# A change to a kernel

A Trainium2 kernel in raw Bass. Each change is traced through the code before it is run; then its result is given, and at the end why.

## The inputs

From the reference program:

~~~python
kernel_name = 'mk_perceiver_d1_seqx_r8_30aa33'
~~~

The reference program's inputs, by name, type and shape:

~~~text
x: float32 [32, 64, 128]
ctx_1024: float32 [32, 1601, 128]
_lenS2: int32 [32]
L0_xattn_Wq: float32 [128, 1024]
L0_xattn_Wk: float32 [128, 1024]
L0_xattn_Wv: float32 [128, 1024]
L0_xattn_Wo: float32 [1024, 128]
L0_xattn_q_norm_w: float32 [64]
L0_xattn_k_norm_w: float32 [64]
L0_attn_w_qkv: float32 [128, 3072]
L0_attn_w_out: float32 [1024, 128]
L0_ffn_w_gate: float32 [384, 128]
L0_ffn_w_up: float32 [384, 128]
L0_ffn_w_down: float32 [128, 384]
~~~

## The kernel

This version passes the check below. Parts that the changes do not touch are left out, as marked.

~~~python
from contextlib import ExitStack
import concourse.bass as bass
from concourse import mybir
F32 = mybir.dt.float32
F32R = mybir.dt.float32r
I32 = mybir.dt.int32
ALU = mybir.AluOpType
ACT = mybir.ActivationFunctionType
AX_X = mybir.AxisListType.X
P = 128
B, L, D = 32, 64, 128
S = 1601
H, HD = 16, 64
HL = H * L
HALF = 512
PAIRS = H // 2
TILES = B * L // P
NC = (S + P - 1) // P
LAST = S - (NC - 1) * P
FF = 384
QBLOCK = 32
EPS = 1e-5
MASKED = -1e30
QMAX = 32767.0
WMAX = 7.0
TINY = 1e-12
ROUND = 12582912.0
EXP_LN = "natural_log_exp_and_others"
def rows_of(c):
    return P if c < NC - 1 else LAST
def bc(ap, shape):
    return ap.unsqueeze(2).to_broadcast(shape)
class Turns:
    def __init__(self, sem, slots, per=1):
        self.sem, self.slots, self.per = sem, slots, per
    def start(self, eng):
        eng.sem_inc(self.sem, self.slots * self.per)
    def ended(self, t, steps=None):
        return (t + self.slots) * self.per + (self.per if steps is None else steps)
    def reusable(self, t):
        return t * self.per + self.per
def newton(dve, v, y, t, out, done, base):
    dve.tensor_tensor(t, y, y, ALU.mult).then_inc(done, 1)
    dve.wait_ge(done, base + 1)
    dve.scalar_tensor_tensor(out=t, in0=t, scalar=-0.5, in1=v, op0=ALU.mult, op1=ALU.mult).then_inc(done, 1)
    dve.wait_ge(done, base + 2)
    dve.scalar_tensor_tensor(out=out, in0=t, scalar=1.5, in1=y, op0=ALU.add, op1=ALU.mult).then_inc(done, 1)
def skewed(eng, tiles, ahead, now):
    ahead(0, 0)
    with eng.Fori(0, tiles // 2 - 1) as i:
        for s in range(2):
            ahead(i * 2 + s + 1, 1 - s)
            now(i * 2 + s, s)
    ahead(tiles - 1, 1)
    now(tiles - 2, 0)
    now(tiles - 1, 1)
# ... lines 57 to 59 left out
    first = 8 * (k // 2) + k % 2
# ... lines 61 to 63 left out
def prepare(nc, sem, keep, x, Wq, Wk, q_norm_w, k_norm_w, lens, qs1, qs2):
    ident, mask = keep
    with ExitStack() as ctx:
        def sb(name, shape, dt=F32):
            return ctx.enter_context(nc.sbuf_tensor(name, shape, dt))
        def ps(name, shape):
            return ctx.enter_context(nc.psum_tensor(name, shape, F32))
# ... lines 71 to 73 left out
        stat = sb("p_stat", [P, 6, TILES])
# ... lines 75 to 92 left out
        bank = [ps(f"p_bank{i}", [P, HALF]) for i in range(8)]
        x_in, w_in, consts = sem("p_x_in"), sem("p_w_in"), sem("p_consts")
# ... lines 95 to 109 left out
        stored = [Turns(sem(f"p_stored{s}"), 1, 32) for s in range(2)]
        block = ctx.enter_context(nc.Block())
        @block.sync
        def _(sp):
            sp.dma_start(xall[:, :].rearrange("p (t d) -> p t d", d=D),
                         x.rearrange("b l d -> (b l) d").rearrange("(t p) d -> p t d", p=P)).then_inc(x_in, 16)
            sp.dma_start(wk[:, :], Wk).then_inc(w_in, 16)
            sp.dma_start(wq[:, :], Wq).then_inc(w_in, 16)
            for half in range(2):
                rows = slice(half * HD, (half + 1) * HD)
                sp.dma_start(qkw[rows, 0:1], q_norm_w.rearrange("(p o) -> p o", o=1)).then_inc(w_in, 16)
                sp.dma_start(qkw[rows, 1:2], k_norm_w.rearrange("(p o) -> p o", o=1)).then_inc(w_in, 16)
            sp.dma_start(len_i[:, :], lens.rearrange("(o n) -> o n", o=1).to_broadcast([P, B])).then_inc(w_in, 16)
            for s in range(2):
                stored[s].start(sp)
            with sp.Fori(0, TILES // 2) as i:
                for s in range(2):
                    sp.wait_ge(lo_ready.sem, lo_ready.ended(i * 2 + s))
                    for part, dram in ((hi, qs1), (lo, qs2)):
                        sp.dma_start(dram[bass.ds(i * 4 + 2 * s, 2), :, :].rearrange("b d n -> d b n"),
                                     part[:, s, :].bitcast(F32).rearrange("p (b n) -> p b n", b=2)).then_inc(stored[s].sem, 16)
            for s in range(2):
                sp.wait_ge(stored[s].sem, stored[s].ended(TILES // 2 - 1))
        @block.gpsimd
        def _(pool):
            pool.memset(ident[:, :], 0.0).then_inc(consts, 1)
            pool.iota(row_i[:, :], [[P, NC]], base=0, channel_multiplier=1).then_inc(msk, 1)
            pool.wait_ge(consts, 1)
            pool.affine_select(out=ident[:, :], in_=ident[:, :], compare_op=ALU.not_equal, fill=1.0,
                               base=0, pattern=[[-1, P]], channel_multiplier=1).then_inc(consts, 1)
            pool.wait_ge(xn_ready, 1)
            with pool.Fori(0, TILES // 2) as i:
                for s in range(2):
                    t = i * 2 + s
                    pool.wait_ge(xt_ps.sem, xt_ps.reusable(t))
                    pool.tensor_copy(xslot[:, s, :], xn[:, bass.ds(t * D, D)]).then_inc(x_slot, 1)
        @block.scalar
        def _(act):
            act.preload_act_table_set(EXP_LN)
            act.wait_ge(ln, 6)
            act.activation(stat[:, 4, :], stat[:, 3, :], ACT.Ln).then_inc(ln_log, 1)
            act.wait_ge(ln_log, 1)
            act.activation(stat[:, 4, :], stat[:, 4, :], ACT.Exp, scale=-0.5).then_inc(ln_exp, 1)
            act.wait_ge(msk, 2)
            for half in range(2):
                act.wait_ge(wkt_ps, half + 1)
                act.activation(wkT[:, half * HALF:(half + 1) * HALF], bank[half][:, :], ACT.Copy,
                               scale=qkw[:, 2:3]).then_inc(wkt_ready, 1)
            q_sq.start(act)
            qt_ready.start(act)
            with act.Fori(0, TILES // 2) as i:
                for s in range(2):
                    t = i * 2 + s
                    for half in range(2):
                        act.wait_ge(q_ps.sem, q_ps.ended(t, half + 1))
                        act.activation(q[:, bass.ds(t * HL + half * HALF, HALF)], bank[2 * s + half][:, :],
                                       ACT.Copy).then_inc(q_saved, 1)
                        act.wait_ge(q_sum.sem, q_sum.reusable(t))
                        act.activation(sq[:, half * HALF:(half + 1) * HALF], bank[2 * s + half][:, :],
                                       ACT.Square).then_inc(q_sq.sem, 1)
            act.wait_ge(qv, 1)
            act.activation(qstat[:, 1, :], qstat[:, 0, :], ACT.Ln).then_inc(qlog, 1)
            act.wait_ge(qlog, 1)
            act.activation(qstat[:, 1, :], qstat[:, 1, :], ACT.Exp, scale=-0.5).then_inc(qexp, 1)
            def copy_qT(t, s):
                act.wait_ge(abs_ps.sem, abs_ps.reusable(t))
                for half in range(2):
                    act.wait_ge(qt_ps.sem, qt_ps.ended(t, half + 1))
                    act.activation(qT[:, s, half * HALF:(half + 1) * HALF], bank[half][:, :],
                                   ACT.Copy).then_inc(qt_ready.sem, 1)
            def high_parts(t, s):
                act.wait_ge(stored[s].sem, stored[s].reusable(turn_of(t, s)))
                for k in range(4):
                    act.wait_ge(abs_ps.sem, abs_ps.ended(t, k + 1))
                    act.activation(heads_of(hi, s, k), as_heads(bank[2 + k]), ACT.Copy).then_inc(hi_ready, 1)
            skewed(act, TILES, copy_qT, high_parts)
# ... lines 186 to 303 left out
LAG = 6
CREDIT = 2 * NC
# ... lines 306 to 319 left out
def cross_attention(nc, sem, keep, ctx_in, Wk, qs1, qs2, ut_out):
    ident, mask = keep
    RING, PRING = 4, 3
    G = HL // P
    UW = D + 1
    with ExitStack() as ctx:
        def sb(name, shape, dt=F32):
            return ctx.enter_context(nc.sbuf_tensor(name, shape, dt))
        def ps(name, shape):
            return ctx.enter_context(nc.psum_tensor(name, shape, F32))
# ... lines 330 to 356 left out
        wk_in, w_hi_ready, w_ready, ones_ready = sem("wk_in"), sem("w_hi_ready"), sem("w_ready"), sem("ones_ready")
# ... lines 358 to 367 left out
        logged = Turns(sem("logged"), CREDIT)
# ... lines 369 to 384 left out
        block = ctx.enter_context(nc.Block())
        def half(h):
            return slice(h * HALF, (h + 1) * HALF)
        def scores_at(p, c, at=0, width=HL):
            return t_sb[0:rows_of(c), bass.ds((p % 2) * (NC * HL) + (c * HL + at), width)]
        @block.sync
        def _(sp):
            def load_stage(p, c):
                s = slot_of(c, RING)
                sp.wait_ge(turned.sem, turned.ended(p * NC + c - back(c, RING)))
                sp.dma_start(stage[0:rows_of(c), s, :],
                             ctx_in[bass.ds(p, 1), c * P:c * P + rows_of(c), :].rearrange("b p d -> (b p) d")
                             ).then_inc(stage_in[s], 16)
            def load_q(p):
                for part, dram in ((q_hi, qs1), (q_lo, qs2)):
                    sp.dma_start(part[:, bass.ds((p % 2) * HL, HL)].bitcast(F32),
                                 dram[bass.ds(p, 1), :, :].rearrange("b d n -> (b d) n")).then_inc(q_in, 16)
            def step(p, c, on):
                if on.scores:
                    load_stage(p, c)
                if c == 5 and on.scores and not (isinstance(p, int) and p == B - 1):
                    sp.wait_ge(scored.sem, scored.ended(p * NC - 1))
                    sp.wait_ge(q_in, p * 32 + 32)
                    load_q(p + 1)
                if c == 9 and on.scores:
                    sp.wait_ge(valued.sem, valued.ended(p * NC - NC - 1))
                    if not isinstance(p, int) or p > 0:
                        sp.wait_ge(rows_in, p * 32)
                    dest = rows1[:, bass.ds((p % 2) * (NC * UW), NC * UW)].rearrange("p (c e) -> p c e", e=UW)
                    src = ctx_in[bass.ds(p, 1), :, :]
                    sp.dma_start(dest[:, 0:NC - 1, 0:D],
                                 src[:, 0:(NC - 1) * P, :].rearrange("b (c p) d -> p (b c) d", p=P)).then_inc(rows_in, 16)
                    sp.dma_start(dest[0:LAST, NC - 1, 0:D],
                                 src[:, (NC - 1) * P:S, :].rearrange("b p d -> (b p) d")).then_inc(rows_in, 16)
            sp.dma_start(u_sb[:, :], Wk).then_inc(wk_in, 16)
            load_q(0)
            each_step(sp, step)
            sp.wait_ge(ut_stored.sem, ut_stored.ended(B - 1))
        @block.gpsimd
        def _(pool):
            def pair(n, c):
                r = rows_of(c)
                pool.wait_ge(squared.sem, squared.ended(n))
                pool.wait_ge(summed.sem, summed.ended(n - 1))
                halves = squares[0:r, :].rearrange("p (h d) -> p h d", d=HD)
                pool.tensor_tensor(pairs[0:r, :].rearrange("p (h d) -> p h d", d=HD // 2),
                                   halves[:, :, 0:HD // 2], halves[:, :, HD // 2:HD], ALU.add
                                   ).then_inc(paired.sem, 1)
            def shift(b, m, c):
                r = rows_of(c)
                if c == 0:
                    pool.wait_ge(best_ready.sem, best_ready.ended(b))
                pool.wait_ge(valued.sem, valued.ended(m - back(c, PRING)))
                pool.tensor_tensor(probs[0:r, slot_of(c, PRING), :], scores_at(b, c),
                                   best_all[0:r, bass.ds((b % 2) * HL, HL)], ALU.subtract
                                   ).then_inc(shifted.sem, 1)
            def step(p, c, on):
                n = p * NC + c
                if on.shift:
                    shift(p - 1 if c + 1 >= LAG else p - 2, n + 1 - NC - LAG, (c + 1 - LAG) % NC)
                if on.next2:
                    pair(n + 2, (c + 2) % NC)
            for turns in (paired, shifted):
                turns.start(pool)
            pair(0, 0)
            pair(1, 1)
            each_step(pool, step)
# ... lines 452 to 697 left out
        self.eng, self.sem, self.n = eng, sem, 0
# ... lines 699 to 702 left out
def layernorm(link, dve, src, out, squares, stat, var_ready, inv_rough, done):
# ... lines 704 to 708 left out
    link(dve.tensor_reduce(stat[:, 2, :], squares, AX_X, ALU.add))
    dve.tensor_scalar(stat[:, 3, :], stat[:, 2, :], 1.0 / D, EPS, ALU.mult, ALU.add).then_inc(var_ready, 1)
    dve.wait_ge(inv_rough, 1)
    link(dve.tensor_tensor(stat[:, 5, :], stat[:, 4, :], stat[:, 4, :], ALU.mult))
    link(dve.scalar_tensor_tensor(out=stat[:, 5, :], in0=stat[:, 5, :], scalar=-0.5, in1=stat[:, 3, :],
                                  op0=ALU.mult, op1=ALU.mult))
    link(dve.scalar_tensor_tensor(out=stat[:, 5, :], in0=stat[:, 5, :], scalar=1.5, in1=stat[:, 4, :],
                                  op0=ALU.add, op1=ALU.mult))
    dve.tensor_tensor(out, out, bc(stat[:, 5, :], full), ALU.mult).then_inc(done, 1)
def rough_inverse_root(act, v, y, ready, logged, done):
    act.wait_ge(ready, 1)
    act.activation(y, v, ACT.Ln).then_inc(logged, 1)
    act.wait_ge(logged, 1)
    act.activation(y, y, ACT.Exp, scale=-0.5).then_inc(done, 1)
def self_attention(nc, sem, ident, x2, x, ut, Wv, Wo, w_qkv, w_out):
    with ExitStack() as ctx:
        def sb(name, shape, dt=F32):
            return ctx.enter_context(nc.sbuf_tensor(name, shape, dt))
        def ps(name):
            return ctx.enter_context(nc.psum_tensor(name, [P, HALF], F32))
# ... lines 729 to 731 left out
        stat = sb("a_stat", [P, 6, TILES])
# ... lines 733 to 753 left out
        sc = [ps(f"a_sc{i}") for i in range(2)]
        tp = [ps(f"a_tp{i}") for i in range(2)]
        ov = [ps(f"a_ov{i}") for i in range(2)]
        w_in, x_in, causal_ready = sem("a_w_in"), sem("a_x_in"), sem("a_causal_ready")
        uT_in = [sem(f"a_uT_in{s}") for s in range(2)]
        wv_turned, wv_saved, wvo_ps, wvo_ready = sem("a_wv_turned"), sem("a_wv_saved"), sem("a_wvo_ps"), sem("a_wvo_ready")
        summed = Turns(sem("a_summed"), 2)
# ... lines 761 to 763 left out
        links, var_ready, logged, inv_rough = sem("a_links"), sem("a_var_ready"), sem("a_logged"), sem("a_inv_rough")
# ... lines 765 to 784 left out
        block = ctx.enter_context(nc.Block())
# ... lines 786 to 791 left out
        def _(sp):
            sp.dma_start(wv[:, :], Wv).then_inc(w_in, 16)
            sp.dma_start(wo[:, :].rearrange("p (g o) -> p g o", o=D), Wo.rearrange("(g p) o -> p g o", p=P)).then_inc(w_in, 16)
            sp.dma_start(wout[:, :].rearrange("p (g o) -> p g o", o=D), w_out.rearrange("(g p) o -> p g o", p=P)).then_inc(w_in, 16)
            sp.dma_start(wqkv[:, :], w_qkv).then_inc(w_in, 16)
            sp.dma_start(x1[:, :].rearrange("p (t d) -> p t d", d=D),
                         x.rearrange("b l d -> (b l) d").rearrange("(t p) d -> p t d", p=P)).then_inc(x_in, 16)
            with sp.Fori(0, TILES // 2) as i:
                for s in range(2):
                    t = i * 2 + s
                    sp.wait_ge(summed.sem, summed.reusable(t))
                    sp.dma_start(uT[:, s, :].rearrange("p (b n) -> p b n", b=2),
                                 ut[bass.ds(t * 2, 2), :, :].rearrange("b d n -> d b n")).then_inc(uT_in[s], 16)
        @block.gpsimd
        def _(pool):
            normed.start(pool)
            pool.memset(causal[:, :], 0.0).then_inc(causal_ready, 1)
            pool.wait_ge(causal_ready, 1)
            pool.affine_select(out=causal[:, :], in_=causal[:, :], compare_op=ALU.is_ge, fill=MASKED, base=0,
                               pattern=[[-1, P]], channel_multiplier=1).then_inc(causal_ready, 1)
            pool.wait_ge(causal_ready, 2)
            pool.memset(causal[L:P, 0:L], MASKED).then_inc(causal_ready, 1)
            pool.wait_ge(causal_ready, 3)
            pool.wait_ge(y_ready, 1)
            def place(t, s):
                pool.wait_ge(y_turned.sem, y_turned.reusable(t))
                pool.tensor_copy(ys[:, s, :], y[:, bass.ds(t * D, D)]).then_inc(y_slot, 1)
            def norm(t, s):
                pool.wait_ge(inv_ready.sem, inv_ready.ended(t))
                p3 = pr[:, s, :].rearrange("p (h j) -> p h j", j=P)
                pool.tensor_tensor(p3, p3, bc(inv[:, s, :], [P, H, P]), ALU.mult).then_inc(normed.sem, 1)
            skewed(pool, TILES, place, norm)
        @block.scalar
        def _(act):
            act.preload_act_table_set(EXP_LN)
            for turns in (sum_saved, qk_ready, exps):
                turns.start(act)
            for h in range(2):
                act.wait_ge(wv_turned, h + 1)
                act.activation(wvT[:, half(h)], work[h][:, :], ACT.Copy).then_inc(wv_saved, 1)
            for k, bank in enumerate((sc[0], sc[1], tp[0], tp[1])):
                act.wait_ge(wvo_ps, k + 1)
                first = 8 * (k // 2) + k % 2
                act.activation(wvo[:, :].rearrange("p (h o) -> p h o", o=D)[:, first:first + 7:2, :],
                               bank[:, :].rearrange("p (h o) -> p h o", o=D), ACT.Copy).then_inc(wvo_ready, 1)
            with act.Fori(0, TILES // 2) as i:
                for s in range(2):
                    t = i * 2 + s
                    act.wait_ge(summed.sem, summed.ended(t))
                    act.wait_ge(sum_turned.sem, sum_turned.reusable(t))
                    act.activation(sumT[:, s, :], ov[s][:, 0:P], ACT.Copy).then_inc(sum_saved.sem, 1)
            rough_inverse_root(act, stat[:, 3, :], stat[:, 4, :], var_ready, logged, inv_rough)
            def ahead(t, s):
                act.wait_ge(sc_ps.sem, sc_ps.reusable(t))
                for k in range(4):
                    act.wait_ge(qk_ps.sem, qk_ps.ended(t, k + 1))
                    to = (qT, kT)[k // 2]
                    act.activation(to[:, s, half(k % 2)], work[(k + 1) % 2][:, :], ACT.Copy).then_inc(qk_ready.sem, 1)
                act.wait_ge(top_ready.sem, top_ready.ended(t))
                for h in range(H):
                    part = pr[:, s, h * P:(h + 1) * P]
                    last = act.activation(part, part, ACT.Exp, bias=top[:, s, h:h + 1],
                                          accum_out=total[:, s, h:h + 1])
                last.then_inc(exps.sem, 1)
            skewed(act, TILES, ahead, lambda t, s: None)
        @block.vector
        def _(dve):
            for turns in (added, v_ready, masked, top_ready, inv_ready, pT_ready, oT_ready, x2_ready):
                turns.start(dve)
            link = Chain(dve, links)
            x3, y3, sq3 = (a[:, :].rearrange("p (t d) -> p t d", d=D) for a in (x1, y, squares))
            dve.wait_ge(x_in, 16)
            with dve.Fori(0, TILES // 2) as i:
                for s in range(2):
                    t = i * 2 + s
                    cols = bass.ds(t * D, D)
                    dve.wait_ge(sum_turned.sem, sum_turned.ended(t))
                    dve.tensor_tensor(x1[:, cols], tp[s][:, 0:D], x1[:, cols], ALU.add).then_inc(added.sem, 1)
            dve.wait_ge(added.sem, added.ended(TILES - 1))
            layernorm(link, dve, x3, y3, sq3, stat, var_ready, inv_rough, y_ready)
            dve.wait_ge(causal_ready, 3)
            def invert(t, s):
                dve.wait_ge(exps.sem, exps.ended(t))
                dve.reciprocal(inv[:, s, :], total[:, s, :]).then_inc(inv_ready.sem, 1)
            def ahead(t, s):
                dve.wait_ge(y_turned.sem, y_turned.ended(t))
# ... lines 878 to 994 left out
                                     start=(g == 0), stop=(g == PAIRS - 1))
                last.then_inc(out_ps.sem, 1)
            skewed(pe, TILES, ahead, now)
def ffn(nc, sem, ident, x2, w_gate, w_up, w_down, out):
    KI = FF // P
    TOK = B * L
    NW = 3 * FF
    NB = NW // QBLOCK
    Q = TOK // HALF
    with ExitStack() as ctx:
        def sb(name, shape, dt=F32):
            return ctx.enter_context(nc.sbuf_tensor(name, shape, dt))
        z = sb("f_z", [P, TILES * D])
        zT = sb("f_zT", [P, TOK])
        stat = sb("f_stat", [P, 6, TILES])
        w = sb("f_w", [P, NW])
        ws = sb("f_ws", [P, 3, NB])
        wT = sb("f_wT", [P, 2 * FF])
        wdT = sb("f_wdT", [P, KI * D])
        up = sb("f_up", [P, KI * TOK])
        gate = sb("f_gate", [P, KI * TOK])
        sig = sb("f_sig", [P, KI * TOK])
        ones = sb("f_ones", [1, P])
        peak = sb("f_peak", [P, 5, 4])
        one = sb("f_one", [1, 5])
        res = sb("f_res", [P, TILES * D])
        bank = [ctx.enter_context(nc.psum_tensor(f"f_bank{i}", [P, HALF], F32)) for i in range(8)]
        w_in, ones_ready = sem("f_w_in"), sem("f_ones_ready")
        links, var_ready, logged, inv_rough, z_ready = (sem(f"f_{n}") for n in
                                                        ("links", "var_ready", "logged", "inv_rough", "z_ready"))
        w_quantized, w_turned, w_saved = sem("f_w_quantized"), sem("f_w_turned"), sem("f_w_saved")
        peak_part, peak_turned, peak_one, peak_spread = (sem(f"f_peak_{n}") for n in ("part", "turned", "one", "spread"))
        z_quantized, z_turned, z_saved = sem("f_z_quantized"), sem("f_z_turned"), sem("f_z_saved")
        proj_ps, proj_saved = sem("f_proj_ps"), sem("f_proj_saved")
        gate_quantized, exp_ready = sem("f_gate_quantized"), sem("f_exp_ready")
        o_quantized, down_ps, res_ready, stored = sem("f_o_quantized"), sem("f_down_ps"), sem("f_res_ready"), sem("f_stored")
        block = ctx.enter_context(nc.Block())
        Z, UP, GATE, SILU, O = range(5)
        @block.sync
        def _(sp):
            for j, weights in enumerate((w_gate, w_up)):
                sp.dma_start(w[:, j * FF:(j + 1) * FF].rearrange("p (k d) -> p k d", d=D),
                             weights.rearrange("(k p) d -> p k d", p=P)).then_inc(w_in, 16)
            sp.dma_start(w[:, 2 * FF:NW], w_down).then_inc(w_in, 16)
            o3 = out.rearrange("b l d -> (b l) d").rearrange("(t p) d -> p t d", p=P)
            for k in range(4):
                sp.wait_ge(res_ready, k + 1)
                sp.dma_start(o3[:, 4 * k:4 * k + 4, :],
                             res[:, k * HALF:(k + 1) * HALF].rearrange("p (t d) -> p t d", d=D)).then_inc(stored, 16)
            sp.wait_ge(stored, 64)
        @block.scalar
        def _(act):
            act.preload_act_table_set(EXP_LN)
            rough_inverse_root(act, stat[:, 3, :], stat[:, 4, :], var_ready, logged, inv_rough)
            for k in range(3):
                act.wait_ge(w_turned, k + 1)
                to = (wT[:, 0:HALF], wT[:, HALF:2 * FF], wdT[:, :])[k]
                act.activation(to, bank[k][:, 0:(HALF, 2 * FF - HALF, KI * D)[k]], ACT.Copy).then_inc(w_saved, 1)
            for k in range(4):
                act.wait_ge(z_turned, k + 1)
                act.activation(zT[:, k * HALF:(k + 1) * HALF], bank[4 + k][:, :], ACT.Copy).then_inc(z_saved, 1)
            for n in range(2 * KI * Q):
                act.wait_ge(proj_ps, n + 1)
                to = (up, gate)[n // (KI * Q)]
                at = n % (KI * Q) * HALF
                act.activation(to[:, at:at + HALF], bank[n % 4][:, :], ACT.Copy).then_inc(proj_saved, 1)
            act.wait_ge(gate_quantized, 1)
            act.activation(sig[:, :], gate[:, :], ACT.Exp, scale=-1.0).then_inc(exp_ready, 1)
        @block.vector
        def _(dve):
            link = Chain(dve, links)
            def find_scale(i, tensor):
                dve.tensor_reduce(peak[:, i, 0:1], tensor, AX_X, ALU.max, apply_absolute_value=True).then_inc(peak_part, 1)
                dve.wait_ge(peak_turned, i + 1)
                dve.tensor_reduce(one[0:1, i:i + 1], bank[7][0:1, 0:P], AX_X, ALU.max).then_inc(peak_one, 1)
                dve.wait_ge(peak_spread, i + 1)
                link(dve.tensor_copy(peak[:, i, 1:2], bank[7][:, P:P + 1]))
                link(dve.tensor_scalar(peak[:, i, 3:4], peak[:, i, 1:2], 1.0 / QMAX, TINY, ALU.mult, ALU.max))
                link(dve.reciprocal(peak[:, i, 2:3], peak[:, i, 3:4]))
            def quantize(i, tensor):
                link(dve.tensor_scalar(tensor, tensor, peak[:, i, 2:3], ROUND, ALU.mult, ALU.add))
                return dve.tensor_scalar(tensor, tensor, -ROUND, peak[:, i, 3:4], ALU.add, ALU.mult)
            dve.memset(ones[:, :], 1.0).then_inc(ones_ready, 1)
            dve.wait_ge(w_in, 48)
            w3 = w[:, :].rearrange("p (b i) -> p b i", i=QBLOCK)
            link(dve.tensor_reduce(ws[:, 0, :], w3, AX_X, ALU.max, apply_absolute_value=True))
            link(dve.tensor_scalar(ws[:, 1, :], ws[:, 0, :], 1.0 / WMAX, TINY, ALU.mult, ALU.max))
            link(dve.reciprocal(ws[:, 2, :], ws[:, 1, :]))
            link(dve.tensor_tensor(w3, w3, bc(ws[:, 2, :], [P, NB, QBLOCK]), ALU.mult))
            link(dve.tensor_scalar(w[:, :], w[:, :], ROUND, -ROUND, ALU.add, ALU.add))
            dve.tensor_tensor(w3, w3, bc(ws[:, 1, :], [P, NB, QBLOCK]), ALU.mult).then_inc(w_quantized, 1)
            layernorm(link, dve, x2[:, :].rearrange("p (t d) -> p t d", d=D), z[:, :].rearrange("p (t d) -> p t d", d=D),
                      res[:, :].rearrange("p (t d) -> p t d", d=D), stat, var_ready, inv_rough, z_ready)
            dve.wait_ge(z_ready, 1)
            find_scale(Z, z[:, :])
            quantize(Z, z[:, :]).then_inc(z_quantized, 1)
            dve.wait_ge(proj_saved, KI * Q)
            find_scale(UP, up[:, :])
            link(quantize(UP, up[:, :]))
            dve.wait_ge(proj_saved, 2 * KI * Q)
            find_scale(GATE, gate[:, :])
            quantize(GATE, gate[:, :]).then_inc(gate_quantized, 1)
            dve.wait_ge(exp_ready, 1)
            link(dve.tensor_scalar(sig[:, :], sig[:, :], 1.0, None, ALU.add))
            link(dve.reciprocal(sig[:, :], sig[:, :]))
            link(dve.tensor_scalar(sig[:, :], sig[:, :], 65536.0, ROUND, ALU.mult, ALU.add))
            link(dve.tensor_scalar(sig[:, :], sig[:, :], -ROUND, 65535.0, ALU.add, ALU.min))
            link(dve.scalar_tensor_tensor(out=gate[:, :], in0=sig[:, :], scalar=2.0 ** -16, in1=gate[:, :],
                                          op0=ALU.mult, op1=ALU.mult))
            find_scale(SILU, gate[:, :])
            link(quantize(SILU, gate[:, :]))
            link(dve.tensor_tensor(gate[:, :], gate[:, :], up[:, :], ALU.mult))
            find_scale(O, gate[:, :])
            quantize(O, gate[:, :]).then_inc(o_quantized, 1)
            for k in range(4):
                dve.wait_ge(down_ps, k + 1)
                part = slice(k * HALF, (k + 1) * HALF)
                dve.tensor_tensor(res[:, part], bank[k][:, :], x2[:, part], ALU.add).then_inc(res_ready, 1)
        @block.tensor
        def _(pe):
            def global_peak(i):
                pe.wait_ge(peak_part, i + 1)
                pe.transpose(bank[7][0:1, 0:P], peak[:, i, 0:1], ident[:, :]).then_inc(peak_turned, 1)
                pe.wait_ge(peak_one, i + 1)
                pe.matmul(bank[7][:, P:P + 1], ones[:, :], one[0:1, i:i + 1], start=True, stop=True).then_inc(peak_spread, 1)
            pe.wait_ge(ones_ready, 1)
            pe.wait_ge(w_quantized, 1)
            for k in range(3):
                for g in range((4, 2, KI)[k]):
                    at = (0, HALF, 2 * FF)[k] + g * P
                    last = pe.transpose(bank[k][:, g * P:(g + 1) * P], w[:, at:at + P], ident[:, :])
                last.then_inc(w_turned, 1)
            global_peak(Z)
            pe.wait_ge(z_quantized, 1)
            for t in range(TILES):
                last = pe.transpose(bank[4 + t // 4][:, (t % 4) * P:(t % 4 + 1) * P], z[:, t * D:(t + 1) * D], ident[:, :])
                if t % 4 == 3:
                    last.then_inc(z_turned, 1)
            pe.wait_ge(w_saved, 3)
            pe.wait_ge(z_saved, 4)
            n = 0
            for first in (KI, 0):
                for k in range(KI):
                    for q in range(Q):
                        if n >= 4:
                            pe.wait_ge(proj_saved, n - 3)
                        pe.matmul(bank[n % 4][:, :], wT[:, (first + k) * P:(first + k + 1) * P],
                                  zT[:, q * HALF:(q + 1) * HALF], start=True, stop=True).then_inc(proj_ps, 1)
                        n += 1
            for i in (UP, GATE, SILU, O):
                global_peak(i)
            pe.wait_ge(o_quantized, 1)
            for t in range(TILES):
                for k in range(KI):
                    last = pe.matmul(bank[t // 4][:, (t % 4) * D:(t % 4 + 1) * D], gate[:, k * TOK + t * P:k * TOK + (t + 1) * P],
                                     wdT[:, k * D:(k + 1) * D], start=(k == 0), stop=(k == KI - 1))
                if t % 4 == 3:
                    last.then_inc(down_ps, 1)
def perceiver_layer(nc, x, ctx_in, lens, xWq, xWk, xWv, xWo, q_norm_w, k_norm_w, w_qkv, w_out, w_gate, w_up, w_down, out):
    with ExitStack() as ctx:
        def sem(name):
            return ctx.enter_context(nc.semaphore(name))
        def scratch(name):
            return nc.dram_tensor(name, (B, D, HL), F32, kind="Internal").ap()
        qs1, qs2, ut = scratch("queries_hi"), scratch("queries_lo"), scratch("u_transposed")
        ident = ctx.enter_context(nc.sbuf_tensor("ident", [P, P], F32))
        with nc.sbuf_tensor("mask", [P, B * NC], F32) as mask:
            keep = (ident, mask)
            prepare(nc, sem, keep, x, xWq, xWk, q_norm_w, k_norm_w, lens, qs1, qs2)
            cross_attention(nc, sem, keep, ctx_in, xWk, qs1, qs2, ut)
        x2 = ctx.enter_context(nc.sbuf_tensor("x2", [P, TILES * D], F32))
        self_attention(nc, sem, ident, x2, x, ut, xWv, xWo, w_qkv, w_out)
        ffn(nc, sem, ident, x2, w_gate, w_up, w_down, out)
_INS = ["x", "ctx_1024", "_lenS2", "L0_xattn_Wq", "L0_xattn_Wk", "L0_xattn_Wv", "L0_xattn_Wo", "L0_xattn_q_norm_w",
        "L0_xattn_k_norm_w", "L0_attn_w_qkv", "L0_attn_w_out", "L0_ffn_w_gate", "L0_ffn_w_up", "L0_ffn_w_down"]
def kernel(**inputs):
    import numpy as _np
    import concourse.bacc as _bacc
    from concourse import mybir as _mybir
    from concourse.bass_utils import run_bass_kernel_spmd as _run
    nc = _bacc.Bacc("TRN2", target_bir_lowering=False, num_devices=1)
    arrays, args = {}, []
    for name in _INS:
        a = _np.ascontiguousarray(inputs[name])
        arrays[f"in_{name}"] = a
        args.append(nc.dram_tensor(f"in_{name}", a.shape, _mybir.dt.from_np(a.dtype), kind="ExternalInput").ap())
    args.append(nc.dram_tensor("out_x", (B, L, D), F32, kind="ExternalOutput").ap())
    perceiver_layer(nc, *args)
    return _run(nc, [arrays], core_ids=[0]).results[0]["out_x"]
~~~

## The check

Each version is built for the chip and then run in the instruction-level simulator with its race detector on. The run must end, and the outputs must be finite and agree with the reference within bounds. A version can fail by a data race, a semaphore race, a deadlock, NaN or inf, wrong values, a read of memory that it has not written, or a refusal by the build. The simulator fills memory that was never written with NaN and refuses most reads of bytes that still belong to an earlier tile.

## Change 1, to the kernel above

~~~diff
--- before.py
+++ after.py
@@ -25,6 +25,8 @@
 WMAX = 7.0
 TINY = 1e-12
 ROUND = 12582912.0
+SIG_ROUND = 192.0
+SIG_MAX = 65535.0 / 65536.0
 EXP_LN = "natural_log_exp_and_others"
 def rows_of(c):
     return P if c < NC - 1 else LAST
@@ -720,7 +722,16 @@
     act.activation(y, v, ACT.Ln).then_inc(logged, 1)
     act.wait_ge(logged, 1)
     act.activation(y, y, ACT.Exp, scale=-0.5).then_inc(done, 1)
-def self_attention(nc, sem, ident, x2, x, ut, Wv, Wo, w_qkv, w_out):
+def quantize_weights(dve, link, w, ws, done):
+    w3 = w[:, :].rearrange("p (b i) -> p b i", i=QBLOCK)
+    blocks = [P, 3 * FF // QBLOCK, QBLOCK]
+    link(dve.tensor_reduce(ws[:, 0, :], w3, AX_X, ALU.max, apply_absolute_value=True))
+    link(dve.tensor_scalar(ws[:, 1, :], ws[:, 0, :], 1.0 / WMAX, TINY, ALU.mult, ALU.max))
+    link(dve.reciprocal(ws[:, 2, :], ws[:, 1, :]))
+    link(dve.tensor_tensor(w3, w3, bc(ws[:, 2, :], blocks), ALU.mult))
+    link(dve.tensor_scalar(w[:, :], w[:, :], ROUND, -ROUND, ALU.add, ALU.add))
+    dve.tensor_tensor(w3, w3, bc(ws[:, 1, :], blocks), ALU.mult).then_inc(done, 1)
+def self_attention(nc, sem, ident, x2, ffn_w, x, ut, Wv, Wo, w_qkv, w_out, w_gate, w_up, w_down):
     with ExitStack() as ctx:
         def sb(name, shape, dt=F32):
             return ctx.enter_context(nc.sbuf_tensor(name, shape, dt))
@@ -754,6 +765,8 @@
         sc = [ps(f"a_sc{i}") for i in range(2)]
         tp = [ps(f"a_tp{i}") for i in range(2)]
         ov = [ps(f"a_ov{i}") for i in range(2)]
+        ws = sb("a_ws", [P, 3, 3 * FF // QBLOCK])
+        ffn_w_in, ffn_w_ready = sem("a_ffn_w_in"), sem("a_ffn_w_ready")
         w_in, x_in, causal_ready = sem("a_w_in"), sem("a_x_in"), sem("a_causal_ready")
         uT_in = [sem(f"a_uT_in{s}") for s in range(2)]
         wv_turned, wv_saved, wvo_ps, wvo_ready = sem("a_wv_turned"), sem("a_wv_saved"), sem("a_wvo_ps"), sem("a_wvo_ready")
@@ -796,6 +809,10 @@
             sp.dma_start(wqkv[:, :], w_qkv).then_inc(w_in, 16)
             sp.dma_start(x1[:, :].rearrange("p (t d) -> p t d", d=D),
                          x.rearrange("b l d -> (b l) d").rearrange("(t p) d -> p t d", p=P)).then_inc(x_in, 16)
+            for j, weights in enumerate((w_gate, w_up)):
+                sp.dma_start(ffn_w[:, j * FF:(j + 1) * FF].rearrange("p (k d) -> p k d", d=D),
+                             weights.rearrange("(k p) d -> p k d", p=P)).then_inc(ffn_w_in, 16)
+            sp.dma_start(ffn_w[:, 2 * FF:3 * FF], w_down).then_inc(ffn_w_in, 16)
             with sp.Fori(0, TILES // 2) as i:
                 for s in range(2):
                     t = i * 2 + s
@@ -860,6 +877,8 @@
                 turns.start(dve)
             link = Chain(dve, links)
             x3, y3, sq3 = (a[:, :].rearrange("p (t d) -> p t d", d=D) for a in (x1, y, squares))
+            dve.wait_ge(ffn_w_in, 48)
+            quantize_weights(dve, link, ffn_w, ws, ffn_w_ready)
             dve.wait_ge(x_in, 16)
             with dve.Fori(0, TILES // 2) as i:
                 for s in range(2):
@@ -995,118 +1014,178 @@
                                      start=(g == 0), stop=(g == PAIRS - 1))
                 last.then_inc(out_ps.sem, 1)
             skewed(pe, TILES, ahead, now)
-def ffn(nc, sem, ident, x2, w_gate, w_up, w_down, out):
+def ffn(nc, sem, ident, x2, w, out):
     KI = FF // P
     TOK = B * L
-    NW = 3 * FF
-    NB = NW // QBLOCK
     Q = TOK // HALF
+    N = KI * Q
+    RB = 6
     with ExitStack() as ctx:
         def sb(name, shape, dt=F32):
             return ctx.enter_context(nc.sbuf_tensor(name, shape, dt))
         z = sb("f_z", [P, TILES * D])
         zT = sb("f_zT", [P, TOK])
         stat = sb("f_stat", [P, 6, TILES])
-        w = sb("f_w", [P, NW])
-        ws = sb("f_ws", [P, 3, NB])
         wT = sb("f_wT", [P, 2 * FF])
         wdT = sb("f_wdT", [P, KI * D])
         up = sb("f_up", [P, KI * TOK])
         gate = sb("f_gate", [P, KI * TOK])
         sig = sb("f_sig", [P, KI * TOK])
         ones = sb("f_ones", [1, P])
-        peak = sb("f_peak", [P, 5, 4])
+        parts = sb("f_parts", [P, 5, N])
+        peak = sb("f_peak", [P, 5, 3])
         one = sb("f_one", [1, 5])
         res = sb("f_res", [P, TILES * D])
         bank = [ctx.enter_context(nc.psum_tensor(f"f_bank{i}", [P, HALF], F32)) for i in range(8)]
-        w_in, ones_ready = sem("f_w_in"), sem("f_ones_ready")
+        ones_ready = sem("f_ones_ready")
         links, var_ready, logged, inv_rough, z_ready = (sem(f"f_{n}") for n in
                                                         ("links", "var_ready", "logged", "inv_rough", "z_ready"))
-        w_quantized, w_turned, w_saved = sem("f_w_quantized"), sem("f_w_turned"), sem("f_w_saved")
+        w_turned, w_saved = sem("f_w_turned"), sem("f_w_saved")
         peak_part, peak_turned, peak_one, peak_spread = (sem(f"f_peak_{n}") for n in ("part", "turned", "one", "spread"))
         z_quantized, z_turned, z_saved = sem("f_z_quantized"), sem("f_z_turned"), sem("f_z_saved")
         proj_ps, proj_saved = sem("f_proj_ps"), sem("f_proj_saved")
-        gate_quantized, exp_ready = sem("f_gate_quantized"), sem("f_exp_ready")
-        o_quantized, down_ps, res_ready, stored = sem("f_o_quantized"), sem("f_down_ps"), sem("f_res_ready"), sem("f_stored")
+        proj_seen = sem("f_proj_seen")
+        gate_rounded, gate_quantized = sem("f_gate_rounded"), sem("f_gate_quantized")
+        sig_ready, sig_quantized = sem("f_sig_ready"), sem("f_sig_quantized")
+        silu_ready, silu_seen, silu_rounded = sem("f_silu_ready"), sem("f_silu_seen"), sem("f_silu_rounded")
+        up_rounded, up_quantized = sem("f_up_rounded"), sem("f_up_quantized")
+        o_ready, o_seen = sem("f_o_ready"), sem("f_o_seen")
+        o_quantized = {e: sem(f"f_o_quantized_{e}") for e in ("dve", "pool")}
+        o_rounded = {e: sem(f"f_o_rounded_{e}") for e in ("dve", "pool")}
+        scale_ready = sem("f_scale_ready")
+        down_ps, res_ready, stored = sem("f_down_ps"), sem("f_res_ready"), sem("f_stored")
         block = ctx.enter_context(nc.Block())
-        Z, UP, GATE, SILU, O = range(5)
+        Z, GATE, UP, SILU, O = range(5)
+        def chunk(n):
+            at = n % KI * TOK + n // KI * HALF
+            return slice(at, at + HALF)
+        def on_pool(n):
+            return n % KI == KI - 1
+        def round_up(eng, i, tensor, cols):
+            return eng.tensor_scalar(tensor[:, cols], tensor[:, cols], peak[:, i, 1:2], ROUND, ALU.mult, ALU.add)
+        def scale_back(eng, i, tensor, cols):
+            return eng.tensor_scalar(tensor[:, cols], tensor[:, cols], -ROUND, peak[:, i, 2:3], ALU.add, ALU.mult)
+        def quantize_o(eng, name):
+            mine = [n for n in range(N) if on_pool(n) == (name == "pool")]
+            for j, n in enumerate(mine):
+                round_up(eng, O, gate, chunk(n)).then_inc(o_rounded[name], 1)
+                eng.wait_ge(o_rounded[name], j + 1)
+                scale_back(eng, O, gate, chunk(n)).then_inc(o_quantized[name], 1)
         @block.sync
         def _(sp):
-            for j, weights in enumerate((w_gate, w_up)):
-                sp.dma_start(w[:, j * FF:(j + 1) * FF].rearrange("p (k d) -> p k d", d=D),
-                             weights.rearrange("(k p) d -> p k d", p=P)).then_inc(w_in, 16)
-            sp.dma_start(w[:, 2 * FF:NW], w_down).then_inc(w_in, 16)
             o3 = out.rearrange("b l d -> (b l) d").rearrange("(t p) d -> p t d", p=P)
-            for k in range(4):
+            for k in range(Q):
                 sp.wait_ge(res_ready, k + 1)
                 sp.dma_start(o3[:, 4 * k:4 * k + 4, :],
                              res[:, k * HALF:(k + 1) * HALF].rearrange("p (t d) -> p t d", d=D)).then_inc(stored, 16)
-            sp.wait_ge(stored, 64)
+            sp.wait_ge(stored, Q * 16)
         @block.scalar
         def _(act):
             act.preload_act_table_set(EXP_LN)
-            rough_inverse_root(act, stat[:, 3, :], stat[:, 4, :], var_ready, logged, inv_rough)
             for k in range(3):
                 act.wait_ge(w_turned, k + 1)
                 to = (wT[:, 0:HALF], wT[:, HALF:2 * FF], wdT[:, :])[k]
                 act.activation(to, bank[k][:, 0:(HALF, 2 * FF - HALF, KI * D)[k]], ACT.Copy).then_inc(w_saved, 1)
-            for k in range(4):
+            rough_inverse_root(act, stat[:, 3, :], stat[:, 4, :], var_ready, logged, inv_rough)
+            act.preload_act_table_set("sigmoid_and_others")
+            for k in range(Q):
                 act.wait_ge(z_turned, k + 1)
-                act.activation(zT[:, k * HALF:(k + 1) * HALF], bank[4 + k][:, :], ACT.Copy).then_inc(z_saved, 1)
-            for n in range(2 * KI * Q):
+                act.activation(zT[:, k * HALF:(k + 1) * HALF], bank[RB - 4 + k][:, :], ACT.Copy).then_inc(z_saved, 1)
+            for n in range(N):
                 act.wait_ge(proj_ps, n + 1)
-                to = (up, gate)[n // (KI * Q)]
-                at = n % (KI * Q) * HALF
-                act.activation(to[:, at:at + HALF], bank[n % 4][:, :], ACT.Copy).then_inc(proj_saved, 1)
-            act.wait_ge(gate_quantized, 1)
-            act.activation(sig[:, :], gate[:, :], ACT.Exp, scale=-1.0).then_inc(exp_ready, 1)
+                act.activation(gate[:, chunk(n)], bank[n % RB][:, :], ACT.Copy).then_inc(proj_saved, 1)
+            for n in range(N):
+                act.wait_ge(proj_ps, N + n + 1)
+                act.activation(up[:, chunk(n)], bank[(N + n) % RB][:, :], ACT.Copy).then_inc(proj_saved, 1)
+                act.wait_ge(gate_quantized, n + 1)
+                act.activation(sig[:, chunk(n)], gate[:, chunk(n)], ACT.Sigmoid).then_inc(sig_ready, 1)
+        @block.gpsimd
+        def _(pool):
+            def quantize_sigmoid(n):
+                pool.wait_ge(sig_ready, n + 1)
+                pool.tensor_scalar(sig[:, chunk(n)], sig[:, chunk(n)], SIG_ROUND, SIG_ROUND + SIG_MAX,
+                                   ALU.add, ALU.min).then_inc(sig_quantized, 1)
+            for n in range(N):
+                pool.wait_ge(gate_rounded, n + 1)
+                scale_back(pool, GATE, gate, chunk(n)).then_inc(gate_quantized, 1)
+                if n >= 2:
+                    quantize_sigmoid(n - 2)
+            quantize_sigmoid(N - 2)
+            quantize_sigmoid(N - 1)
+            pool.wait_ge(scale_ready, UP + 1)
+            for n in range(N):
+                pool.wait_ge(proj_saved, N + n + 1)
+                round_up(pool, UP, up, chunk(n)).then_inc(up_rounded, 1)
+            for n in range(N):
+                pool.wait_ge(up_rounded, n + 1)
+                scale_back(pool, UP, up, chunk(n)).then_inc(up_quantized, 1)
+            pool.wait_ge(scale_ready, SILU + 1)
+            for n in range(N):
+                round_up(pool, SILU, gate, chunk(n)).then_inc(silu_rounded, 1)
+            pool.wait_ge(scale_ready, O + 1)
+            quantize_o(pool, "pool")
         @block.vector
         def _(dve):
             link = Chain(dve, links)
-            def find_scale(i, tensor):
-                dve.tensor_reduce(peak[:, i, 0:1], tensor, AX_X, ALU.max, apply_absolute_value=True).then_inc(peak_part, 1)
+            def find_scale(i, maxima, unit=None):
+                dve.tensor_reduce(peak[:, i, 0:1], maxima, AX_X, ALU.max, apply_absolute_value=True).then_inc(peak_part, 1)
                 dve.wait_ge(peak_turned, i + 1)
                 dve.tensor_reduce(one[0:1, i:i + 1], bank[7][0:1, 0:P], AX_X, ALU.max).then_inc(peak_one, 1)
                 dve.wait_ge(peak_spread, i + 1)
-                link(dve.tensor_copy(peak[:, i, 1:2], bank[7][:, P:P + 1]))
-                link(dve.tensor_scalar(peak[:, i, 3:4], peak[:, i, 1:2], 1.0 / QMAX, TINY, ALU.mult, ALU.max))
-                link(dve.reciprocal(peak[:, i, 2:3], peak[:, i, 3:4]))
-            def quantize(i, tensor):
-                link(dve.tensor_scalar(tensor, tensor, peak[:, i, 2:3], ROUND, ALU.mult, ALU.add))
-                return dve.tensor_scalar(tensor, tensor, -ROUND, peak[:, i, 3:4], ALU.add, ALU.mult)
+                if unit is None:
+                    link(dve.tensor_scalar(peak[:, i, 2:3], bank[7][:, P:P + 1], 1.0 / QMAX, TINY, ALU.mult, ALU.max))
+                    dve.reciprocal(peak[:, i, 1:2], peak[:, i, 2:3]).then_inc(scale_ready, 1)
+                else:
+                    link(dve.tensor_scalar(peak[:, i, 2:3], bank[7][:, P:P + 1], 1.0 / QMAX, unit, ALU.mult, ALU.mult))
+                    link(dve.tensor_scalar(peak[:, i, 2:3], peak[:, i, 2:3], TINY, None, ALU.max))
+                    link(dve.reciprocal(peak[:, i, 1:2], peak[:, i, 2:3]))
+                    dve.tensor_tensor(peak[:, i, 1:2], peak[:, i, 1:2], unit, ALU.mult).then_inc(scale_ready, 1)
+                dve.wait_ge(scale_ready, i + 1)
+            def take_maximum(i, n, source, done):
+                dve.tensor_reduce(parts[:, i, n:n + 1], source, AX_X, ALU.max, apply_absolute_value=True).then_inc(done, 1)
             dve.memset(ones[:, :], 1.0).then_inc(ones_ready, 1)
-            dve.wait_ge(w_in, 48)
-            w3 = w[:, :].rearrange("p (b i) -> p b i", i=QBLOCK)
-            link(dve.tensor_reduce(ws[:, 0, :], w3, AX_X, ALU.max, apply_absolute_value=True))
-            link(dve.tensor_scalar(ws[:, 1, :], ws[:, 0, :], 1.0 / WMAX, TINY, ALU.mult, ALU.max))
-            link(dve.reciprocal(ws[:, 2, :], ws[:, 1, :]))
-            link(dve.tensor_tensor(w3, w3, bc(ws[:, 2, :], [P, NB, QBLOCK]), ALU.mult))
-            link(dve.tensor_scalar(w[:, :], w[:, :], ROUND, -ROUND, ALU.add, ALU.add))
-            dve.tensor_tensor(w3, w3, bc(ws[:, 1, :], [P, NB, QBLOCK]), ALU.mult).then_inc(w_quantized, 1)
             layernorm(link, dve, x2[:, :].rearrange("p (t d) -> p t d", d=D), z[:, :].rearrange("p (t d) -> p t d", d=D),
                       res[:, :].rearrange("p (t d) -> p t d", d=D), stat, var_ready, inv_rough, z_ready)
             dve.wait_ge(z_ready, 1)
             find_scale(Z, z[:, :])
-            quantize(Z, z[:, :]).then_inc(z_quantized, 1)
-            dve.wait_ge(proj_saved, KI * Q)
-            find_scale(UP, up[:, :])
-            link(quantize(UP, up[:, :]))
-            dve.wait_ge(proj_saved, 2 * KI * Q)
-            find_scale(GATE, gate[:, :])
-            quantize(GATE, gate[:, :]).then_inc(gate_quantized, 1)
-            dve.wait_ge(exp_ready, 1)
-            link(dve.tensor_scalar(sig[:, :], sig[:, :], 1.0, None, ALU.add))
-            link(dve.reciprocal(sig[:, :], sig[:, :]))
-            link(dve.tensor_scalar(sig[:, :], sig[:, :], 65536.0, ROUND, ALU.mult, ALU.add))
-            link(dve.tensor_scalar(sig[:, :], sig[:, :], -ROUND, 65535.0, ALU.add, ALU.min))
-            link(dve.scalar_tensor_tensor(out=gate[:, :], in0=sig[:, :], scalar=2.0 ** -16, in1=gate[:, :],
-                                          op0=ALU.mult, op1=ALU.mult))
-            find_scale(SILU, gate[:, :])
-            link(quantize(SILU, gate[:, :]))
-            link(dve.tensor_tensor(gate[:, :], gate[:, :], up[:, :], ALU.mult))
-            find_scale(O, gate[:, :])
-            quantize(O, gate[:, :]).then_inc(o_quantized, 1)
-            for k in range(4):
+            for k in range(Q):
+                cols = slice(k * HALF, (k + 1) * HALF)
+                link(round_up(dve, Z, z, cols))
+                scale_back(dve, Z, z, cols).then_inc(z_quantized, 1)
+            for n in range(N):
+                dve.wait_ge(proj_saved, n + 1)
+                take_maximum(GATE, n, gate[:, chunk(n)], proj_seen)
+            dve.wait_ge(proj_seen, N)
+            find_scale(GATE, parts[:, GATE, :])
+            for n in range(N):
+                round_up(dve, GATE, gate, chunk(n)).then_inc(gate_rounded, 1)
+                dve.wait_ge(proj_saved, N + n + 1)
+                take_maximum(UP, n, up[:, chunk(n)], proj_seen)
+            dve.wait_ge(proj_seen, 2 * N)
+            find_scale(UP, parts[:, UP, :])
+            for n in range(N + 1):
+                if n < N:
+                    dve.wait_ge(sig_quantized, n + 1)
+                    dve.scalar_tensor_tensor(out=gate[:, chunk(n)], in0=sig[:, chunk(n)], scalar=-SIG_ROUND,
+                                             in1=gate[:, chunk(n)], op0=ALU.add, op1=ALU.mult).then_inc(silu_ready, 1)
+                if n > 0:
+                    dve.wait_ge(silu_ready, n)
+                    take_maximum(SILU, n - 1, gate[:, chunk(n - 1)], silu_seen)
+            dve.wait_ge(silu_seen, N)
+            find_scale(SILU, parts[:, SILU, :])
+            for n in range(N + 1):
+                if n < N:
+                    dve.wait_ge(silu_rounded, n + 1)
+                    dve.wait_ge(up_quantized, n + 1)
+                    dve.scalar_tensor_tensor(out=gate[:, chunk(n)], in0=gate[:, chunk(n)], scalar=-ROUND,
+                                             in1=up[:, chunk(n)], op0=ALU.add, op1=ALU.mult).then_inc(o_ready, 1)
+                if n > 0:
+                    dve.wait_ge(o_ready, n)
+                    take_maximum(O, n - 1, gate[:, chunk(n - 1)], o_seen)
+            dve.wait_ge(o_seen, N)
+            find_scale(O, parts[:, O, :], unit=peak[:, SILU, 2:3])
+            quantize_o(dve, "dve")
+            for k in range(Q):
                 dve.wait_ge(down_ps, k + 1)
                 part = slice(k * HALF, (k + 1) * HALF)
                 dve.tensor_tensor(res[:, part], bank[k][:, :], x2[:, part], ALU.add).then_inc(res_ready, 1)
@@ -1118,33 +1197,35 @@
                 pe.wait_ge(peak_one, i + 1)
                 pe.matmul(bank[7][:, P:P + 1], ones[:, :], one[0:1, i:i + 1], start=True, stop=True).then_inc(peak_spread, 1)
             pe.wait_ge(ones_ready, 1)
-            pe.wait_ge(w_quantized, 1)
             for k in range(3):
                 for g in range((4, 2, KI)[k]):
                     at = (0, HALF, 2 * FF)[k] + g * P
                     last = pe.transpose(bank[k][:, g * P:(g + 1) * P], w[:, at:at + P], ident[:, :])
                 last.then_inc(w_turned, 1)
+            pe.wait_ge(w_saved, 3)
             global_peak(Z)
-            pe.wait_ge(z_quantized, 1)
+            for k in range(Q):
+                pe.wait_ge(z_quantized, k + 1)
+                for j in range(4):
+                    t = 4 * k + j
+                    last = pe.transpose(bank[RB - 4 + k][:, j * P:(j + 1) * P], z[:, t * D:(t + 1) * D], ident[:, :])
+                last.then_inc(z_turned, 1)
+            for n in range(2 * N):
+                q, k = n % N // KI, n // N * KI + n % KI
+                if n < N:
+                    pe.wait_ge(z_saved, max(q + 1, min(n - 1, Q)))
+                if n >= RB:
+                    pe.wait_ge(proj_saved, n - RB + 1)
+                pe.matmul(bank[n % RB][:, :], wT[:, k * P:(k + 1) * P],
+                          zT[:, q * HALF:(q + 1) * HALF], start=True, stop=True).then_inc(proj_ps, 1)
+                if n == N + 1:
+                    global_peak(GATE)
+            for i in (UP, SILU, O):
+                global_peak(i)
             for t in range(TILES):
-                last = pe.transpose(bank[4 + t // 4][:, (t % 4) * P:(t % 4 + 1) * P], z[:, t * D:(t + 1) * D], ident[:, :])
-                if t % 4 == 3:
-                    last.then_inc(z_turned, 1)
-            pe.wait_ge(w_saved, 3)
-            pe.wait_ge(z_saved, 4)
-            n = 0
-            for first in (KI, 0):
-                for k in range(KI):
-                    for q in range(Q):
-                        if n >= 4:
-                            pe.wait_ge(proj_saved, n - 3)
-                        pe.matmul(bank[n % 4][:, :], wT[:, (first + k) * P:(first + k + 1) * P],
-                                  zT[:, q * HALF:(q + 1) * HALF], start=True, stop=True).then_inc(proj_ps, 1)
-                        n += 1
-            for i in (UP, GATE, SILU, O):
-                global_peak(i)
-            pe.wait_ge(o_quantized, 1)
-            for t in range(TILES):
+                if t % 4 == 0:
+                    for name in ("dve", "pool"):
+                        pe.wait_ge(o_quantized[name], sum(on_pool(n) == (name == "pool") for n in range(KI * (t // 4 + 1))))
                 for k in range(KI):
                     last = pe.matmul(bank[t // 4][:, (t % 4) * D:(t % 4 + 1) * D], gate[:, k * TOK + t * P:k * TOK + (t + 1) * P],
                                      wdT[:, k * D:(k + 1) * D], start=(k == 0), stop=(k == KI - 1))
@@ -1163,8 +1244,9 @@
             prepare(nc, sem, keep, x, xWq, xWk, q_norm_w, k_norm_w, lens, qs1, qs2)
             cross_attention(nc, sem, keep, ctx_in, xWk, qs1, qs2, ut)
         x2 = ctx.enter_context(nc.sbuf_tensor("x2", [P, TILES * D], F32))
-        self_attention(nc, sem, ident, x2, x, ut, xWv, xWo, w_qkv, w_out)
-        ffn(nc, sem, ident, x2, w_gate, w_up, w_down, out)
+        ffn_w = ctx.enter_context(nc.sbuf_tensor("ffn_w", [P, 3 * FF], F32))
+        self_attention(nc, sem, ident, x2, ffn_w, x, ut, xWv, xWo, w_qkv, w_out, w_gate, w_up, w_down)
+        ffn(nc, sem, ident, x2, ffn_w, out)
 _INS = ["x", "ctx_1024", "_lenS2", "L0_xattn_Wq", "L0_xattn_Wk", "L0_xattn_Wv", "L0_xattn_Wo", "L0_xattn_q_norm_w",
         "L0_xattn_k_norm_w", "L0_attn_w_qkv", "L0_attn_w_out", "L0_ffn_w_gate", "L0_ffn_w_up", "L0_ffn_w_down"]
 def kernel(**inputs):
~~~

### Trace

1. The diff in order.
 - Constants `SIG_ROUND`, `SIG_MAX`.
 - `quantize_weights`: the old weight arithmetic as a function.
 - `self_attention`: new `ws`, semaphores `ffn_w_in`, `ffn_w_ready`; SP loads `ffn_w` with three DMAs; DVE waits 48 and quantizes.
 - `ffn` set-up: `w` is an argument, `parts` [P,5,12] is new, `peak` shrinks to [P,5,3], many semaphores, `chunk`, `on_pool`, rounding helpers.
 - Scalar: reordered inverse root, Sigmoid table, chunked gate/up/sigmoid.
 - Pool: a new stream of rounding work.
 - Vector: chunked maxima, `find_scale` with `unit`.
 - Tensor: banks 0–5 as a ring, z in banks 2–5, `global_peak(GATE)` inside the projection loop.
 - Caller: `ffn_w` allocated beside `x2`.

2. Who fills `w` before PE reads it, now that the wait on `w_quantized` is gone? Three loads add 16 each to `ffn_w_in`; `dve.wait_ge(ffn_w_in, 48)` takes all three. The columns 0:384, 384:768, 768:1152 cover the tile. Every step but the last is in `link`, and the last increments `ffn_w_ready`, which no printed line waits on. Does anything order it before PE's transposes? In `ffn`, DVE's later `ones` memset increments `ones_ready`, and PE runs `pe.wait_ge(ones_ready, 1)` first. The write also lies many DVE instructions earlier, in a Block that has ended: the phases already hand over `ident`, `x2` and freed memory at that boundary. `Chain.__call__` is left out; its use is the old one.

3. Space. `ffn_w` is 1152·4 = 4608 bytes and lives through attention; `ws` adds 3·36·4 = 432. The attention total cannot be formed, since allocations are left out. `ffn` itself gains 240 bytes of `parts`, loses `peak` and `ws` bytes, and `w` only moves.

4. Early PSUM use. Weights go to banks 0, 1, 2; z block k goes to bank `RB - 4 + k`, which is 2, 3, 4, 5. Can z overwrite the weights in bank 2? `pe.wait_ge(w_saved, 3)` precedes `global_peak(Z)` and the z transposes. ACT copies weights before `rough_inverse_root`, so there is no cycle: the weights need only PE and `ones_ready`, then ACT answers `var_ready`, DVE finishes `z` and enters `find_scale(Z)`. Each z block is rounded inside `link`, scaled back, then `z_quantized` k+1.

5. Does a projection hit a z bank still being copied? The wait is `max(q + 1, min(n - 1, Q))`.
 - n=0: 1, bank 0. n=1: 1, bank 1. Both were freed by `w_saved`.
 - n=2: 1, bank 2 (z block 0 copied). n=3: q=1, 2, bank 3. n=4: 3, bank 4. n=5: 4, bank 5.
 - n=6: bank 0, `proj_saved` 1. n=11: q=3, 4 saved, `proj_saved` 6. n=23: `proj_saved` 18, the copy of n=17, bank 5.
 Each bank is copied before rewriting, and `zT` block q is always in.

6. Indices. `chunk(n)` starts at (n%3)·2048 + (n//3)·512. PE has q = n%12//3 and k = n//12·3 + n%3: n=0 gives gate block 0, n=7 gives gate block 1 at q=2, n=12 gives k=3, the first up block, n=23 k=5, q=3. `wT` holds gate first. ACT sends 0–11 to `gate`, 12–23 to `up`, matching.

7. Can the interleaving deadlock? PE issues n=13 after `proj_saved` 8, then waits in `global_peak(GATE)` for `peak_part` 2. DVE needs `proj_saved` 12, and ACT copies all twelve gate chunks before anything that depends on the scale. Then DVE rounds chunk 0 (`gate_rounded` 1), Pool scales it (`gate_quantized` 1), ACT having copied up chunk 0 runs sigmoid 0.
 For n=5, DVE rounds 5, then waits `proj_saved` 18. ACT's up 5 follows sigmoid 4, which needs `gate_quantized` 5, hence `gate_rounded` 5, already given. Matmul 17 needs `proj_saved` 12. Pool at n=5 does sigmoid 3, needing `sig_ready` 4, whose chunk Pool scaled two trips earlier. Last, n=11 needs matmul 23 and `proj_saved` 18, met. Pool drains sigmoids 10 and 11 after the loop. No cycle.

8. Peak counters. The order Z, GATE, UP, SILU, O is the same on DVE and PE, so `peak_part` i+1, `peak_turned`, `peak_one`, `peak_spread` and `scale_ready` each reach 5 in step. Does bank 7 collide between PE and DVE? PE's matmul follows `peak_one`, after DVE's row read; the next transpose needs the next `peak_part`, after DVE waited `scale_ready`, which follows its column read. The ring never uses bank 7.

9. Does a DVE pass overtake a reader of `gate`? `silu` on chunk n waits `sig_quantized` n+1, which Pool gives after `sig_ready`, after ACT read `gate`, after Pool's `gate_quantized`. So both writes and ACT's read are finished. The maximum of chunk n-1 waits `silu_ready` n; twelve `silu_seen` precede the SILU reduction and scale. Pool's SILU rounding follows `scale_ready` 4, so those maxima are done. The product waits `silu_rounded` n+1 and `up_quantized` n+1. Pool's up rounding follows `scale_ready` 3, after all 24 `proj_seen`. `parts` rows 1–4 are fully written; row 0 is never read.

10. Final quantization. Pool takes n = 2, 5, 8, 11, DVE the other eight. Pool starts on `scale_ready` 5, after `o_seen` 12. PE at t=0 waits dve 2, pool 1; t=4: 4, 2; t=12: 8, 4. Those are exactly the chunks of each q. Banks 0–3 were copied by ACT long before. `stored` ends at 64.

11. Values. Near 192 the fp32 spacing is 2^-16, so adding 192 rounds sigmoid to 1/65536; 192 + 65535/65536 is representable, so the clamp equals 65535. For 1.0, 193 becomes 192.99998. DVE subtracts 192 exactly. The old code divided by 65536 after the same rounding.
 SILU stays as integer codes; the product is code·up. With `unit` = SILU scale, `peak[O,2]` = max·unit/32767 and `peak[O,1]` = unit/`peak[O,2]`, so rounding and scaling return true units. Last-bit differences can move a code by one part in 32767.

12. Operand legality. Pool touches only SBUF (`gate`, `up`, `sig`, `peak`); the Trainium skill's PSUM page bars it from PSUM, and no Pool operand lies there. Its dependent reads all have a wait between. Does the table change lose a function? The skill's ScalarE page lists sigmoid as anchor of `sigmoid_and_others`, with copy in every set; Ln and Exp run before the switch.

13. Weighing: no fault is met. The riskiest access is matmul 2–5 writing banks that held z, closed by `max(q + 1, min(n - 1, Q))`; next is PE reading `w`, closed by `ones_ready` behind DVE's earlier write. The unformed attention space total and the Pool pointer-scalar forms leave small doubt. The forecast is a pass.

Verdict before the run: it passes the check (chance of passing: 86 in 100).

### Result

The version passed the check.

## Why change 1 passed

A near version failed with a data race:

~~~text
PsumBankConflict: PSUM bank conflict (core 0): Activation READ(f_bank0) and the earlier DVE READ(f_bank0) both use PSUM bank 0, partitions 0-31, and nothing orders them: the earlier instruction is DVE instruction #4342 and engine Activation is only synchronized with DVE instructions through #4341.
Prior Instruction I-7690 : DVE TensorReduce wait:S[f_proj_ps]>=1 out=[dt.float32@f_parts_set+12:[[60, 128], [1, 1]]] in=[dt.float32@f_bank0_set:[[512, 128], [1, 512]]] op=AluOpType.max axis=AxisListType.X apply_absolute_value=True  update:S[f_proj_seen]++1
[cut]
~~~

From that version to this one:

~~~diff
--- before.py
+++ after.py
@@ -1154,13 +1154,12 @@
                 scale_back(dve, Z, z, cols).then_inc(z_quantized, 1)
             for n in range(N):
-                dve.wait_ge(proj_ps, n + 1)
-                take_maximum(GATE, n, bank[n % RB][:, :], proj_seen)
+                dve.wait_ge(proj_saved, n + 1)
+                take_maximum(GATE, n, gate[:, chunk(n)], proj_seen)
             dve.wait_ge(proj_seen, N)
             find_scale(GATE, parts[:, GATE, :])
             for n in range(N):
-                dve.wait_ge(proj_saved, n + 1)
                 round_up(dve, GATE, gate, chunk(n)).then_inc(gate_rounded, 1)
-                dve.wait_ge(proj_ps, N + n + 1)
-                take_maximum(UP, n, bank[(N + n) % RB][:, :], proj_seen)
+                dve.wait_ge(proj_saved, N + n + 1)
+                take_maximum(UP, n, up[:, chunk(n)], proj_seen)
             dve.wait_ge(proj_seen, 2 * N)
             find_scale(UP, parts[:, UP, :])
@@ -1218,5 +1217,4 @@
                 if n >= RB:
                     pe.wait_ge(proj_saved, n - RB + 1)
-                    pe.wait_ge(proj_seen, n - RB + 1)
                 pe.matmul(bank[n % RB][:, :], wT[:, k * P:(k + 1) * P],
                           zT[:, q * HALF:(q + 1) * HALF], start=True, stop=True).then_inc(proj_ps, 1)
~~~

The place that could most easily have broken is the per-chunk maximum, which needs each projection result just as ScalarE evacuates the same bank. In the passing version VectorE runs `dve.wait_ge(proj_saved, n + 1)` and then reads `gate[:, chunk(n)]`, the SBUF copy; for up it waits `N + n + 1` and reads `up[:, chunk(n)]`. The copy has finished by then, and VectorE reads no ring bank while the projections run.

The near version waited on `proj_ps` and reduced `bank[n % RB][:, :]`. ScalarE's copy waits on the same count, so nothing ordered the two readers. The message shows a DVE TensorReduce waiting `S[f_proj_ps]>=1`, reading `f_bank0` and writing `f_parts` at element 12, which is row GATE, n = 0. The Activation instruction is not printed; likely it is gate copy 0.

The deciding rule is in the message, and the Trainium skill's PSUM page agrees: two engines on one bank and quadrant collide, reads against reads included. On a chip that page predicts `PSUM_COLLISION` and wrong data if the accesses overlap in time; not run.

Because VectorE no longer reads those banks during the projections, PE can drop its `proj_seen` wait: `pe.wait_ge(proj_saved, n - RB + 1)` covers the only remaining reader.

The trace in hindsight. The forecast was right, but no step named the risk that the near version met. Step 7 cites its protection ("DVE needs `proj_saved` 12", "then waits `proj_saved` 18") for deadlock only; step 8 tests PE against DVE on bank 7, and no step tests ScalarE against VectorE on ring banks 0 to 5.

Step 7 is loose, though its chain holds, in "n=11 needs matmul 23 and `proj_saved` 18": VectorE's wait there is N + n + 1 = 24; 18 is the count that matmul 23 itself needs (23 − 6 + 1).

The other counts recompute. The result settles, for the build and simulator, the doubts of steps 3 and 13 about space and Pool's pointer scalars. Step 3's attention total rested on left-out allocations, and step 2 on the left-out `Chain.__call__` and the Block boundary.

To carry over. When a reduction is added beside an existing PSUM evacuation on another engine, check whether both merely wait for the matmul: two reads of one bank and quadrant need an order too, or the second reader must use the saved SBUF copy after the copy's own semaphore.
